# A change to a kernel

A Trainium2 kernel in raw Bass. Each change is traced through the code before it is run; then its result is given, and at the end why.

## The inputs

From the reference program:

~~~python
kernel_name = 'mk_perceiver_d1_seqx_r4_138c11'
~~~

The reference program's inputs, by name, type and shape:

~~~text
x: float32 [32, 64, 256]
ctx_1024: float32 [32, 1601, 256]
L0_xattn_Wq: float32 [256, 256]
L0_xattn_bq: float32 [256]
L0_xattn_Wk: float32 [256, 256]
L0_xattn_bk: float32 [256]
L0_xattn_Wv: float32 [256, 256]
L0_xattn_bv: float32 [256]
L0_xattn_Wp: float32 [256, 256]
L0_xattn_bp: float32 [256]
L0_attn_attn_circuit_params: float32 [16, 16]
L0_attn_ffn_circuit_params: float32 [16]
L0_attn_w1: float32 [1024, 16]
L0_attn_b1: float32 [1024]
L0_attn_w2: float32 [256, 1024]
L0_attn_b2: float32 [256]
L0_attn_gamma1: float32 [256]
L0_attn_beta1: float32 [256]
L0_attn_gamma2: float32 [256]
L0_attn_beta2: float32 [256]
L0_ffn_sg: float32 [704, 256]
L0_ffn_su: float32 [704, 256]
L0_ffn_sd: float32 [256, 704]
L0_ffn_rg: float32 [7, 704, 256]
L0_ffn_ru: float32 [7, 704, 256]
L0_ffn_rd: float32 [7, 256, 704]
L0_ffn_wr: float32 [7, 256]
L0_ffn_rb: float32 [7]
~~~

## The kernel

This version passes the check below. Parts that the changes do not touch are left out, as marked.

~~~python
import numpy as np
from contextlib import ExitStack
import concourse.bass as bass
from concourse import mybir
F32 = mybir.dt.float32
F32R = mybir.dt.float32r
ALU = mybir.AluOpType
ACT = mybir.ActivationFunctionType
AX = mybir.AxisListType
P = 128
B, SQ, D = 32, 64, 256
SK = 1601
H, HD = 16, 16
NC = D // P
PAIRS = H // 2
QK = 4
KQ = 402
SKP = QK * KQ
KLAST = SK - (QK - 1) * KQ
KT = -(-SK // P)
KTL = SK - (KT - 1) * P
TG = -(-KT // 4)
NT = B * SQ // P
# ... lines 24 to 29 stand in the diff
FC = FF // P
E, EI = 7, 704
EC = -(-EI // P)
NEXP = E + 1
TOK = B * SQ
GT = 4
NG = NT // GT
TWO_PI_PARTS = (6.28125, 1.93500518798828125e-3, 3.0199159819567e-7)
ROUND = 12582912.0
def rows_keys(t):
    return P if t < KT - 1 else KTL
def project_queries(nc, x, wq, bq, ident, q_scr):
    with ExitStack() as ctx:
        sb = lambda n, s, d=F32: ctx.enter_context(nc.sbuf_tensor(n, s, d))
        sem = lambda n: ctx.enter_context(nc.semaphore(n))
        x_sb = sb("q_x", [P, NT, D])
        wq_sb = sb("q_wq", [P, NC, D])
        bq_sb = sb("q_bq", [P, NC])
        id_sb = sb("q_id", [P, P])
# ... lines 49 to 53 left out
        xT = sb("q_xT", [P, NC, TOK])
        qT = sb("q_qT", [P, 2, 512])
        q_hi = sb("q_hi", [P, NC, TOK], F32R)
        q_lo = sb("q_lo", [P, NC, TOK], F32R)
        ps_t = ctx.enter_context(nc.psum_tensor("q_pst", [P, 2, 512], F32))
        ps_q = ctx.enter_context(nc.psum_tensor("q_psq", [P, 2, 512], F32))
        w_loaded, x_loaded, stored = sem("q_w_loaded"), sem("q_x_loaded"), sem("q_stored")
        stat_done, aggr_done, var_done, pow_set, pow_done, norm_done = (
            sem("q_stat"), sem("q_aggr"), sem("q_var"), sem("q_pset"), sem("q_pow"), sem("q_norm"))
        t_filled, t_copied, q_filled, q_biased, q_split = (
            sem("q_tf"), sem("q_tc"), sem("q_qf"), sem("q_qb"), sem("q_split"))
        block = ctx.enter_context(nc.Block())
        @block.sync
        def _(sp):
            sp.dma_start(x_sb[:], x.rearrange("t p d -> p t d")).then_inc(x_loaded, 16)
            sp.dma_start(wq_sb[:], wq).then_inc(w_loaded, 16)
# ... lines 70 to 77 stand in the diff
            nc.gpsimd.memset(expo[:], -0.5).then_inc(pow_set, 1)
            pool.wait_ge(pow_set, 1)
            pool.wait_ge(var_done, 1)
            nc.gpsimd.tensor_tensor(out=rstd[:], in0=vare[:], in1=expo[:], op=ALU.pow).then_inc(pow_done, 1)
        @block.vector
        def _(dve):
            dve.wait_ge(x_loaded, 16)
            for t in range(NT):
                nc.vector.bn_stats(out=stats[:, t, :], in_=x_sb[:, t, :]).then_inc(stat_done, 1)
            for t in range(NT):
                dve.wait_ge(stat_done, t + 1)
                nc.vector.bn_aggr(out=mv[:, t, :], in_=stats[:, t, :]).then_inc(aggr_done, 1)
            dve.wait_ge(aggr_done, NT)
            nc.vector.tensor_scalar(vare[:], mv[:, :, 1], EPS, None, ALU.add).then_inc(var_done, 1)
            dve.wait_ge(pow_done, 1)
            for t in range(NT):
                nc.vector.tensor_scalar(x_sb[:, t, :], x_sb[:, t, :], mv[:, t, 0:1], rstd[:, t:t + 1],
                                        ALU.subtract, ALU.mult).then_inc(norm_done, 1)
            for i in range(NC * NG):
# ... lines 97 to 100 left out
                nc.vector.tensor_scalar(qT[:, i % 2, :], ps_q[:, i % 2, :], bq_sb[:, m:m + 1], SCALE,
                                        ALU.add, ALU.mult).then_inc(q_biased, 1)
                dve.wait_ge(q_biased, i + 1)
                hi = q_hi[:, m, g * 512:(g + 1) * 512]
                nc.vector.tensor_copy(hi, qT[:, i % 2, :]).then_inc(q_split, 1)
                dve.wait_ge(q_split, 2 * i + 1)
                nc.vector.tensor_tensor(q_lo[:, m, g * 512:(g + 1) * 512], qT[:, i % 2, :], hi.bitcast(F32),
# ... lines 108 to 115 left out
        def _(pe):
            pe.wait_ge(w_loaded, 48)
            for g in range(NG):
                for k in range(NC):
# ... lines 120 to 123 left out
                    for j in range(GT):
                        mm = nc.tensor.transpose(ps_t[:, i % 2, j * P:(j + 1) * P],
                                                 x_sb[:, GT * g + j, k * P:(k + 1) * P], id_sb[:])
                    mm.then_inc(t_filled, 1)
            for g in range(NG):
                pe.wait_ge(t_copied, NC * (g + 1))
                for m in range(NC):
                    i = g * NC + m
                    if i >= 2:
                        pe.wait_ge(q_biased, i - 1)
                    for k in range(NC):
                        mm = nc.tensor.matmul(ps_q[:, i % 2, :], wq_sb[:, k, m * P:(m + 1) * P],
                                              xT[:, k, g * 512:(g + 1) * 512], start=(k == 0), stop=(k == NC - 1))
                    mm.then_inc(q_filled, 1)
def cross_attention(nc, ctxT, x, q_scr, wk, bk, wv, bv, wp, rows, ident, sel4, hmask, x1_scr):
    with ExitStack() as ctx:
        sb = lambda n, s, d=F32: ctx.enter_context(nc.sbuf_tensor(n, s, d))
        ps = lambda n, s: ctx.enter_context(nc.psum_tensor(n, s, F32))
# ... lines 142 to 148 stand in the diff
        w_raw = probs[:, 0, 0:2 * NC * D].rearrange("p (w k d) -> p w k d", w=2, k=NC)
        w_hi, w_lo = sb("a_whi", [P, 2, NC, D], F32R), sb("a_wlo", [P, 2, NC, D], F32R)
# ... lines 151 to 159 stand in the diff
        nmax = sb("a_nmax", [P, 2, PAIRS])
        esum = sb("a_esum", [P, 2, PAIRS, 2])
        rsum, rinv = sb("a_rsum", [P, PAIRS]), sb("a_rinv", [P, PAIRS])
        o_head = sb("a_oh", [P, PAIRS, HD])
        oT = sb("a_oT", [P, 2, P])
# ... lines 165 to 170 stand in the diff
        t_filled, t_copied_act, t_copied_dve = sem("a_tf"), sem("a_tca"), sem("a_tcd")
        o_filled, o_copied = sem("a_of"), sem("a_oc")
        sum_filled, sum_step, head_ready, hT_filled, hT_copied = (
            sem("a_suf"), sem("a_sus"), sem("a_hr"), sem("a_htf"), sem("a_htc"))
        y_filled, y_biased, x1_ready, x1_free = sem("a_yf"), sem("a_yb"), sem("a_x1r"), sem("a_x1f")
# ... lines 176 to 201 stand in the diff
            with sp.Fori(1, NT - 1) as it:
                body(it, False, False)
            body(NT - 1, False, True)
            sp.wait_ge(x1_ready, NT - 1)
            sp.dma_start(x_t[:], x[NT - 1]).then_inc(x_loaded, 16)
            sp.wait_ge(x1_ready, NT)
            sp.dma_start(x1_scr[NT - 1], x1_t[:]).then_inc(x1_free, 16)
            sp.wait_ge(x1_free, 16 * NT + 1)
        @block.gpsimd
        def _(pool):
            def split_ctx(n, s):
                pool.wait_ge(ctx_loaded, 16 * n + 16)
                nc.gpsimd.tensor_tensor(out=tick[:], in0=tick[:], in1=tick[:], op=ALU.mult).then_inc(ticked, 1)
                nc.gpsimd.tensor_copy(c_hi[:, s], raw[:]).then_inc(ctx_hi_done, 1)
                pool.wait_ge(ctx_hi_done, n + 1)
# ... lines 217 to 232 stand in the diff
            nc.gpsimd.tensor_copy(w_hi[:], w_raw).then_inc(w_split, 1)
            pool.wait_ge(w_split, 1)
            nc.gpsimd.tensor_tensor(out=w_lo[:], in0=w_raw, in1=w_hi[:].bitcast(F32), op=ALU.subtract).then_inc(w_split, 1)
            split_ctx(0, 0)
            spread_queries(0, 0)
            split_ctx(1, 1)
            def body(it, first, last):
                for b in range(2):
                    n = 2 * it + b
                    if not (last and b == 1):
                        if not (first and b == 0):
                            pool.wait_ge(s_filled, PAIRS * n)
                        spread_queries(n + 1, (b + 1) % 2)
                    if not last:
                        pool.wait_ge(kv_filled, STEPS * (n + 1))
# ... lines 248 to 253 left out
        def _(act):
# ... lines 255 to 257 left out
            def exponentials(g, b, p):
                act.wait_ge(max_ready, g + 1)
                pr = probs[:, p % 2, :].rearrange("p (b k) -> p b k", b=QK)
                bias = nmax[:, b, p:p + 1]
                nc.scalar.activation(pr[:, 0:QK - 1, :], ps_s[:, 0:QK - 1, 0:KQ], ACT.Exp, bias=bias,
                                     accum_out=esum[:, b, p, 0:1])
                nc.scalar.activation(pr[:, QK - 1, 0:KLAST], ps_s[:, QK - 1, 0:KLAST], ACT.Exp, bias=bias,
# ... lines 265 to 268 left out
            def body(it, first, last):
                for b in range(2):
                    for p in range(PAIRS):
                        g = PAIRS * (2 * it + b) + p
                        start = first and b == 0 and p == 0
# ... lines 274 to 277 left out
                        if not start:
                            copy_out(g - 1, b if p > 0 else 1 - b, (p - 1) % PAIRS)
            body(0, True, False)
            with act.Fori(1, NT - 1) as it:
                body(it, False, False)
            body(NT - 1, False, True)
            g = PAIRS * B - 1
            copy_tiles(g, 0)
            copy_tiles(g, 1)
            copy_out(g, 1, PAIRS - 1)
        @block.vector
        def _(dve):
            def row_max(g, b, p):
                dve.wait_ge(s_filled, g + 1)
# ... lines 292 to 306 stand in the diff
                        nc.vector.tensor_copy(v_sb[0:KTL, slot, t, :], ps_k[0:KTL, 0:D]).then_inc(kv_copied, 1)
            def copy_tiles(g, i):
                dve.wait_ge(t_filled, TG * g + i + 1)
                if i < TG - 1:
                    nc.vector.tensor_copy(pT[:, 4 * i:4 * i + 4, :], ps_t[:, i % 2, :].rearrange("p (t q) -> p t q", q=P)).then_inc(t_copied_dve, 1)
                else:
                    nc.vector.tensor_copy(pT[0:KTL, KT - 1, :], ps_t[0:KTL, i % 2, 0:P]).then_inc(t_copied_dve, 1)
            def normalise(n, b):
                dve.wait_ge(probs_ready, PAIRS * (n + 1))
                nc.vector.tensor_tensor(rsum[:], esum[:, b, :, 0], esum[:, b, :, 1], ALU.add).then_inc(sum_step, 1)
                dve.wait_ge(sum_step, 2 * n + 1)
                nc.vector.reciprocal(rinv[:], rsum[:]).then_inc(sum_step, 1)
                dve.wait_ge(sum_step, 2 * n + 2)
                dve.wait_ge(sum_filled, n + 1)
                for e in range(2):
                    r = slice(SQ * e, SQ * (e + 1))
                    last = nc.vector.tensor_tensor(
                        o_head[r, :, :], ps_k[r, 0:D].rearrange("p (j e d) -> p j e d", e=2, d=HD)[:, :, e, :],
                        rinv[r, :].unsqueeze(2).to_broadcast([SQ, PAIRS, HD]), ALU.mult)
                last.then_inc(head_ready, 1)
            def copy_heads(n, b):
                dve.wait_ge(hT_filled, n + 1)
                for e in range(2):
                    last = nc.vector.tensor_scalar(oT[:, e, SQ * b:SQ * (b + 1)], ps_k[:, SQ * e:SQ * (e + 1)],
                                                   bv_sb[:, e:e + 1], None, ALU.add)
                last.then_inc(hT_copied, 1)
            def residual(t):
                dve.wait_ge(y_filled, t + 1)
                nc.vector.tensor_tensor(y_t[:], ps_k[:, 0:D], bp_sb[:], ALU.add).then_inc(y_biased, 1)
                dve.wait_ge(y_biased, t + 1)
                dve.wait_ge(x_loaded, 16 * (t + 1))
                dve.wait_ge(x1_free, 16 * t + 1)
                nc.vector.tensor_tensor(x1_t[:], y_t[:], x_t[:], ALU.add).then_inc(x1_ready, 1)
            nc.vector.memset(x1_t[:], 0.0).then_inc(x1_free, 1)
            dve.wait_ge(const_loaded, 16 * 9)
            for s in range(STEPS):
                copy_step(0, 0, s)
            def body(it, first, last):
                for b in range(2):
                    n = 2 * it + b
                    ahead = not (last and b == 1)
                    behind = not (first and b == 0)
# ... lines 349 to 361 stand in the diff
                            copy_heads(n - 1, 1 - b)
                        if behind and p == 5 and b == 0:
                            residual(it - 1)
            body(0, True, False)
            with dve.Fori(1, NT - 1) as it:
                body(it, False, False)
            body(NT - 1, False, True)
            copy_tiles(PAIRS * B - 1, 2)
            copy_tiles(PAIRS * B - 1, 3)
            normalise(B - 1, 1)
            copy_heads(B - 1, 1)
            residual(NT - 1)
        @block.tensor
        def _(pe):
            def three(out, a, b, start, stop):
                nc.tensor.matmul(out, a[0], b[0], start=start, stop=False)
                nc.tensor.matmul(out, a[0], b[1], start=False, stop=False)
                return nc.tensor.matmul(out, a[1], b[0], start=False, stop=stop)
# ... lines 380 to 403 stand in the diff
                    r = rows_keys(t)
                    mm = nc.tensor.transpose(ps_t[0:r, i % 2, (t % 4) * P:(t % 4 + 1) * P],
                                             probs[:, p % 2, t * P:t * P + r], id_sb[:])
                mm.then_inc(t_filled, 1)
            def weigh(b, p, i):
                for t in range(4 * i, min(4 * i + 4, KT)):
                    r, c = rows_keys(t), 32 * (t % 4)
                    mm = nc.tensor.matmul(ps_o[c:c + 32, 0:P], v_sb[0:r, b, t, 32 * p:32 * p + 32], pT[0:r, t, :],
                                          start=(t < 4), stop=(t + 4 >= KT))
                return mm
            def sum_parts(n, b):
                pe.wait_ge(o_copied, PAIRS * (n + 1))
                for p in range(PAIRS):
                    mm = nc.tensor.matmul(ps_k[:, 32 * p:32 * p + 32], o_part[:, b, p, :], sel_sb[:], start=True, stop=True)
                mm.then_inc(sum_filled, 1)
            def turn_heads(n):
                pe.wait_ge(head_ready, n + 1)
                nc.tensor.transpose(ps_k[:, 0:P], o_head[:].rearrange("p j d -> p (j d)"), id_sb[:]).then_inc(hT_filled, 1)
            def project_out(t):
                pe.wait_ge(hT_copied, 2 * t + 2)
                for e in range(2):
                    mm = nc.tensor.matmul(ps_k[:, 0:D], oT[:, e, :], wp_sb[:, e, :], start=(e == 0), stop=(e == 1))
                mm.then_inc(y_filled, 1)
            def slot_tail(g, p, b, n, slot, steps):
                if g is not None:
                    if not isinstance(g, int) or g > 0:
# ... lines 430 to 436 stand in the diff
                    if not isinstance(g, int) or g > 0:
                        pe.wait_ge(o_copied, g)
                    weigh(b, p, 0)
                    turn(p, 2)
# ... lines 441 to 447 stand in the diff
                    weigh(b, p, 2)
                    weigh(b, p, 3).then_inc(o_filled, 1)
            pe.wait_ge(const_loaded, 16 * 9)
            pe.wait_ge(w_split, 2)
            pe.wait_ge(ctx_split, 1)
            for s in range(STEPS):
                step(0, 0, s)
            def body(it, first, last):
                for b in range(2):
                    n = 2 * it + b
                    ahead = not (last and b == 1)
                    behind = not (first and b == 0)
                    pe.wait_ge(bd_ready, n + 1)
                    pe.wait_ge(kv_copied, STEPS * (n + 1))
                    if ahead:
# ... lines 463 to 473 stand in the diff
                            pe.wait_ge(hT_copied, n)
                        if behind and p == 6 and b == 0:
                            pe.wait_ge(y_biased, it)
# ... lines 477 to 483 stand in the diff
                            turn_heads(n - 1)
                        if behind and p == 5 and b == 0:
                            project_out(it - 1)
            body(0, True, False)
            with pe.Fori(1, NT - 1) as it:
# ... lines 489 to 495 stand in the diff
class Chain:
    def __init__(self, eng, sem):
        self.eng, self.sem, self.n = eng, sem, 0
    def __call__(self, ins):
        self.n += 1
        ins.then_inc(self.sem, 1)
        return self.n
    def wait(self, n=None):
        self.eng.wait_ge(self.sem, self.n if n is None else n)
def circuit_ffn(nc, x1_scr, rows, w1, b1, w2, wr, rb, ident, x2_scr, x3_scr, mix_scr):
    with ExitStack() as ctx:
        sb = lambda n, s, d=F32: ctx.enter_context(nc.sbuf_tensor(n, s, d))
        ps = lambda n, s: ctx.enter_context(nc.psum_tensor(n, s, F32))
        sem = lambda n: ctx.enter_context(nc.semaphore(n))
        x1, a, t, c = (sb(f"f_{n}", [P, NT, D]) for n in ("x1", "a", "t", "c"))
        row = sb("f_rows", [P, 6, D])
# ... lines 512 to 515 left out
        w1_sb, b1_sb, w2_sb = sb("f_w1", [16, FF]), sb("f_b1", [P, FC]), sb("f_w2", [P, FC, D])
        wr_sb, rb_sb, id_sb = sb("f_wr", [P, NC, E]), sb("f_rb", [P, E]), sb("f_id", [P, P])
# ... lines 518 to 522 left out
        loaded, stored = sem("f_ld"), sem("f_st")
        dv, var_done, pow_done, angle_ready, sin_done, x3_ready = sem("f_dv"), sem("f_vd"), sem("f_pd"), sem("f_ar"), sem("f_sd"), sem("f_x3r")
        qt_filled, qt_copied, h_filled, h_copied, f_filled, f_added = sem("f_qf"), sem("f_qc"), sem("f_hf"), sem("f_hc"), sem("f_ff"), sem("f_fa")
        xt_filled, xt_copied, l_filled, exp_in, exp_done, mix_ready = sem("f_xf"), sem("f_xc"), sem("f_lf"), sem("f_ei"), sem("f_ed"), sem("f_mr")
        q_ready, x2_ready = sem("f_qr"), sem("f_x2r")
# ... lines 528 to 530 left out
        def _(sp):
            for dst, src in ((x1[:], x1_scr.rearrange("t p d -> p t d")), (row[:], rows), (w1_sb[:], w1), (b1_sb[:], b1),
                             (w2_sb[:], w2), (wr_sb[:], wr), (rb_sb[:], rb), (id_sb[:], ident)):
                sp.dma_start(dst, src).then_inc(loaded, 16)
            sp.wait_ge(x2_ready, 1)
            sp.dma_start(x2_scr.rearrange("t p d -> p t d"), x1[:]).then_inc(stored, 16)
            sp.wait_ge(x3_ready, 1)
            sp.dma_start(x3_scr.rearrange("t p d -> p t d"), a[:]).then_inc(stored, 16)
            sp.wait_ge(mix_ready, 1)
            sp.dma_start(mix_scr, mix[:]).then_inc(stored, 16)
            sp.wait_ge(stored, 48)
# ... lines 542 to 549 left out
        def _(dve):
# ... lines 551 to 555 left out
            def bc(r, n=NT):
                return row[:, r, :].unsqueeze(1).to_broadcast([P, n, D])
            def layer_norm(dst, src):
                for i in range(NT):
                    ch(nc.vector.bn_stats(out=stats[:, i, :], in_=src[:, i, :]))
# ... lines 561 to 567 left out
                for i in range(NT):
                    ch(nc.vector.tensor_scalar(dst[:, i, :], src[:, i, :], mv[:, i, 0:1], rstd[:, i:i + 1], ALU.subtract, ALU.mult))
                ch.wait()
            def angle(dst, src, tmp):
                v(nc.vector.tensor_scalar(tmp, src, 1.0 / (2.0 * np.pi), ROUND, ALU.mult, ALU.add))
                v(nc.vector.tensor_scalar(tmp, tmp, ROUND, None, ALU.subtract))
                v(nc.vector.scalar_tensor_tensor(out=dst, in0=tmp, scalar=-TWO_PI_PARTS[0], in1=src, op0=ALU.mult, op1=ALU.add))
                v(nc.vector.scalar_tensor_tensor(out=dst, in0=tmp, scalar=-TWO_PI_PARTS[1], in1=dst, op0=ALU.mult, op1=ALU.add))
                v(nc.vector.scalar_tensor_tensor(out=dst, in0=tmp, scalar=-TWO_PI_PARTS[2], in1=dst, op0=ALU.mult, op1=ALU.add))
                nc.vector.scalar_tensor_tensor(out=dst, in0=dst, scalar=-1.0, in1=dst, op0=ALU.mult, op1=ALU.max).then_inc(angle_ready, 1)
            def cumprod(z):
                for j in range(1, 16):
                    v(nc.vector.tensor_tensor(z[:, :, j], z[:, :, j], z[:, :, j - 1], ALU.mult))
            v(nc.vector.memset(half_pi[:], float(np.pi / 2)))
# ... lines 582 to 589 left out
            v(nc.vector.tensor_tensor(a[:], a[:], bc(G1), ALU.mult))
# ... lines 591 to 599 left out
            for g in range(NG):
                dve.wait_ge(qt_filled, g + 1)
                nc.vector.tensor_copy(qT[:], ps_q[:]).then_inc(qt_copied, 1)
                for j in range(GT):
                    i = g * GT + j
                    dve.wait_ge(f_filled, i + 1)
                    nc.vector.tensor_tensor(c[:, i, :], ps_f[:, i % 2, 0:D], t[:, i, :], ALU.add).then_inc(f_added, 1)
            dve.wait_ge(f_added, NT)
            layer_norm(a, c)
            v(nc.vector.tensor_tensor(a[:], a[:], bc(G2), ALU.mult))
# ... lines 610 to 621 left out
            bt = lambda z, n=E: z.unsqueeze(2).to_broadcast([P, NT, n])
            v(nc.vector.tensor_tensor(lg[:], ps_l[:, 0:NT * E].rearrange("p (t e) -> p t e", e=E), rb_sb[:].unsqueeze(1).to_broadcast([P, NT, E]), ALU.add))
# ... lines 624 to 628 left out
            v(nc.vector.tensor_tensor(pr[:], pr[:], bt(tiny[:]), ALU.mult))
# ... lines 630 to 637 left out
            v(nc.vector.tensor_tensor(pr[:], pr[:], rank[:], ALU.mult))
# ... lines 639 to 641 left out
            v(nc.vector.tensor_tensor(mix[:, :, 1:], pr[:], bt(tiny[:]), ALU.mult))
# ... lines 643 to 660 left out
        def _(pe):
            pe.wait_ge(loaded, 16 * 8)
            pe.wait_ge(q_ready, 1)
            for g in range(NG):
                if g > 0:
                    pe.wait_ge(qt_copied, g)
                for j in range(GT):
                    mm = nc.tensor.transpose(ps_q[:, j * P:(j + 1) * P], qt[:, g * GT + j, :], id_sb[:])
                mm.then_inc(qt_filled, 1)
# ... lines 670 to 676 left out
                for j in range(GT):
# ... lines 678 to 680 left out
                    for m in range(FC):
                        mm = nc.tensor.matmul(ps_f[:, i % 2, 0:D], hT[:, m, j * P:(j + 1) * P], w2_sb[:, m, :], start=(m == 0), stop=(m == FC - 1))
                    mm.then_inc(f_filled, 1)
            pe.wait_ge(x3_ready, 1)
            for i in range(NT):
                if i >= 2:
                    pe.wait_ge(xt_copied, i - 1)
                for k in range(NC):
                    mm = nc.tensor.transpose(ps_x[:, i % 2, k * P:(k + 1) * P], a[:, i, k * P:(k + 1) * P], id_sb[:])
                mm.then_inc(xt_filled, 1)
                pe.wait_ge(xt_copied, i + 1)
                for k in range(NC):
                    mm = nc.tensor.matmul(ps_l[:, i * E:(i + 1) * E], xT[:, i % 2, k, :], wr_sb[:, k, :], start=(k == 0), stop=(k == NC - 1))
                mm.then_inc(l_filled, 1)
def experts(nc, x2_scr, x3_scr, mix_scr, wg, wu, wd, ident, out):
    with ExitStack() as ctx:
        sb = lambda n, s, d=F32: ctx.enter_context(nc.sbuf_tensor(n, s, d))
        ps = lambda n, s: ctx.enter_context(nc.psum_tensor(n, s, F32))
        sem = lambda n: ctx.enter_context(nc.semaphore(n))
        IP = EC * P
        tick = sb("e_tick", [P, 1])
        ticked = sem("e_tk")
        acc, xr, mix, id_sb = sb("e_acc", [P, NT, D]), sb("e_x", [P, D]), sb("e_mix", [P, NT, NEXP]), sb("e_id", [P, P])
        x_hi, x_lo = sb("e_xhi", [P, NC, TOK], F32R), sb("e_xlo", [P, NC, TOK], F32R)
        g_raw, u_raw, d_raw = sb("e_gr", [P, NC, IP]), sb("e_ur", [P, NC, IP]), sb("e_dr", [P, EC, D])
        g_hi, g_lo, u_hi, u_lo = (sb(f"e_{n}", [P, NC, IP], F32R) for n in ("gh", "gl", "uh", "ul"))
        d_hi, d_lo = (sb(f"e_{n}", [P, EC, D], F32R) for n in ("dh", "dl"))
# ... lines 708 to 710 left out
        loaded, x_loaded, w_loaded, stored = sem("e_ld"), sem("e_xl"), sem("e_wl"), sem("e_st")
        xt_filled, x_split, w_hi_done, w_split = sem("e_xf"), sem("e_xs"), sem("e_wh"), sem("e_ws")
        g_filled, g_done, h_done, h_hi_done, h_split = sem("e_gf"), sem("e_gd"), sem("e_hd"), sem("e_hhd"), sem("e_hs")
        y_filled, y_added = sem("e_yf"), sem("e_ya")
# ... lines 715 to 718 left out
        def _(sp):
            sp.dma_start(id_sb[:], ident).then_inc(loaded, 16)
# ... lines 721 to 726 left out
            def load(e):
                for dst, src in ((g_raw, wg), (u_raw, wu), (d_raw, wd)):
                    sp.dma_start(dst[:], src[bass.ds(e, 1)].rearrange("a p k i -> p (a k) i")).then_inc(w_loaded, 16)
# ... lines 730 to 734 left out
            sp.dma_start(out.rearrange("t p d -> p t d"), acc[:]).then_inc(stored, 16)
            sp.wait_ge(stored, 16)
        @block.gpsimd
        def _(pool):
            def split(e):
                pool.wait_ge(w_loaded, 16 * WG * (e + 1))
                if not isinstance(e, int) or e > 0:
                    pool.wait_ge(y_filled, NT * e)
                nc.gpsimd.tensor_tensor(out=tick[:], in0=tick[:], in1=tick[:], op=ALU.mult).then_inc(ticked, 1)
                for raw_w, hi in ((g_raw, g_hi), (u_raw, u_hi), (d_raw, d_hi)):
                    nc.gpsimd.tensor_copy(hi[:], raw_w[:]).then_inc(w_hi_done, 1)
                for i, (raw_w, hi, lo) in enumerate(((g_raw, g_hi, g_lo), (u_raw, u_hi, u_lo), (d_raw, d_hi, d_lo))):
                    pool.wait_ge(w_hi_done, WG * e + i + 1)
                    nc.gpsimd.tensor_tensor(out=lo[:], in0=raw_w[:], in1=hi[:].bitcast(F32), op=ALU.subtract).then_inc(w_split, 1)
# ... lines 749 to 754 left out
        def _(dve):
            dve.wait_ge(loaded, 48)
            for t in range(NT):
                dve.wait_ge(xt_filled, t + 1)
                src = ps_x[:, t % 2, 0:NC * P].rearrange("p (k t) -> p k t", k=NC)
                hi = x_hi[:, :, t * P:(t + 1) * P]
                nc.vector.tensor_copy(hi, src).then_inc(x_split, 1)
                dve.wait_ge(x_split, 2 * t + 1)
                nc.vector.tensor_tensor(x_lo[:, :, t * P:(t + 1) * P], src, hi.bitcast(F32), ALU.subtract).then_inc(x_split, 1)
            def body(e, first):
                for g in range(NG):
                    for c in range(EC):
                        i = PER * e + EC * g + c
                        dve.wait_ge(g_done, i + 1)
                        if c == 0 and not (first and g == 0):
                            dve.wait_ge(y_filled, NT * e + GT * g)
                        nc.vector.tensor_tensor(h[:, c % 2, :], ps_u[:, c % 2, :], act_g[:, c % 2, :], ALU.mult).then_inc(h_done, 1)
# ... lines 772 to 775 left out
                    for j in range(GT):
                        t = GT * g + j
                        dve.wait_ge(y_filled, NT * e + t + 1)
                        nc.vector.scalar_tensor_tensor(out=acc[:, t, :], in0=ps_y[:, t % 2, 0:D], scalar=mix_e(e, t),
                                                       in1=acc[:, t, :], op0=ALU.mult, op1=ALU.add).then_inc(y_added, 1)
            def mix_e(e, t):
                return mix[:, t, bass.ds(e, 1)]
# ... lines 783 to 786 left out
        def _(act):
            def body(e):
                for g in range(NG):
                    for c in range(EC):
                        i = PER * e + EC * g + c
                        act.wait_ge(g_filled, i + 1)
                        if not (isinstance(i, int) and i < 2):
# ... lines 794 to 799 left out
        def _(pe):
            def three(out, a, b, start, stop):
                nc.tensor.matmul(out, a[0], b[0], start=start, stop=False)
                nc.tensor.matmul(out, a[0], b[1], start=False, stop=False)
                return nc.tensor.matmul(out, a[1], b[0], start=False, stop=stop)
            pe.wait_ge(loaded, 48)
            for t in range(NT):
# ... lines 807 to 809 left out
                for k in range(NC):
                    mm = nc.tensor.transpose(ps_x[:, t % 2, k * P:(k + 1) * P], xr[:, k * P:(k + 1) * P], id_sb[:])
                mm.then_inc(xt_filled, 1)
            pe.wait_ge(x_split, 2 * NT)
            def body(e, first):
                pe.wait_ge(w_split, WG * (e + 1))
                for g in range(NG):
                    cols = slice(g * 512, (g + 1) * 512)
                    for c in range(EC):
                        i = PER * e + EC * g + c
                        if not (isinstance(i, int) and i < 2):
                            pe.wait_ge(h_done, i - 1)
                        for bank, w in ((ps_g, (g_hi, g_lo)), (ps_u, (u_hi, u_lo))):
                            for k in range(NC):
                                mm = three(bank[:, c % 2, :], [z[:, k, c * P:(c + 1) * P] for z in w],
                                           [z[:, k, cols] for z in (x_hi, x_lo)], k == 0, k == NC - 1)
                        mm.then_inc(g_filled, 1)
                    pe.wait_ge(h_split, PER * e + EC * (g + 1))
                    for j in range(GT):
                        t = GT * g + j
                        if not (first and t < 2):
                            pe.wait_ge(y_added, NT * e + t - 1)
                        for c in range(EC):
                            mm = three(ps_y[:, t % 2, 0:D], [z[:, c, j * P:(j + 1) * P] for z in (h_hi, h_lo)],
                                       [z[:, c, :] for z in (d_hi, d_lo)], c == 0, c == EC - 1)
                        mm.then_inc(y_filled, 1)
            body(0, True)
            with pe.Fori(1, NEXP) as e:
                body(e, False)
# ... lines 839 to 845 stand in the diff
    cross_attention(nc, ins["ctxT"], ins["x"], q_scr, ins["wk"], ins["bk"], ins["wv"], ins["bv"], ins["wp"],
                    ins["rows"], ins["ident"], ins["sel4"], ins["hmask"], x1_scr)
    circuit_ffn(nc, x1_scr, ins["rows"], ins["w1"], ins["b1"], ins["w2"], ins["wr"], ins["rb"], ins["ident"],
                x2_scr, x3_scr, mix_scr)
    experts(nc, x2_scr, x3_scr, mix_scr, ins["wg"], ins["wu"], ins["wd"], ins["ident"], out)
def kernel(**inputs):
    import concourse.bacc as bacc
    from concourse.bass_utils import run_bass_kernel_spmd as run
    a = {k: np.asarray(v) for k, v in inputs.items()}
    chunked = lambda m: np.ascontiguousarray(m.reshape(m.shape[0] // P, P, -1).transpose(1, 0, 2))
    wide = lambda r: np.broadcast_to(r, (P,) + r.shape)
    ctx = a["ctx_1024"]
    ctx = np.concatenate([ctx, np.repeat(ctx[:, -1:], SKP - SK, axis=1)], axis=1)
    heads = lambda v: v.reshape(PAIRS, 2, HD, *v.shape[1:]).swapaxes(0, 1).reshape(2, P, *v.shape[1:])
    pad = EC * P - EI
    def up(shared, routed):
        w = np.concatenate([shared[None], routed]).transpose(0, 2, 1)
        w = np.pad(w, ((0, 0), (0, 0), (0, pad)))
        return w.reshape(NEXP, NC, P, EC * P).transpose(0, 2, 1, 3)
    wd = np.concatenate([a["L0_ffn_sd"][None], a["L0_ffn_rd"]]).transpose(0, 2, 1)
    wd = np.pad(wd, ((0, 0), (0, pad), (0, 0))).reshape(NEXP, EC, P, D).transpose(0, 2, 1, 3)
    data = {
        "x": a["x"].reshape(NT, P, D),
        "ctxT": ctx.transpose(0, 2, 1).reshape(B, NC, P, SKP).transpose(0, 2, 1, 3),
        "wq": chunked(a["L0_xattn_Wq"].T), "bq": a["L0_xattn_bq"].reshape(NC, P).T,
        "wk": chunked(a["L0_xattn_Wk"].T), "bk": a["L0_xattn_bk"].reshape(NC, P).T,
        "wv": chunked(a["L0_xattn_Wv"].T), "bv": heads(a["L0_xattn_bv"]).T,
        "wp": heads(np.ascontiguousarray(a["L0_xattn_Wp"].T)).transpose(1, 0, 2),
        "rows": wide(np.stack([a["L0_xattn_bp"], a["L0_attn_gamma1"], a["L0_attn_beta1"], a["L0_attn_b2"],
                               a["L0_attn_gamma2"], a["L0_attn_beta2"]])),
        "w1": a["L0_attn_w1"].T, "b1": a["L0_attn_b1"].reshape(FC, P).T, "w2": chunked(a["L0_attn_w2"].T),
        "wr": chunked(a["L0_ffn_wr"].T), "rb": wide(a["L0_ffn_rb"]),
# ... lines 878 to 884 stand in the diff
    for name in data:
        data[name] = np.ascontiguousarray(data[name])
        ins[name] = nc.dram_tensor("in_" + name, data[name].shape, mybir.dt.from_np(data[name].dtype), kind="ExternalInput").ap()
    out = nc.dram_tensor("out", (NT, P, D), F32, kind="ExternalOutput").ap()
    build(nc, ins, out)
    r = run(nc, [{"in_" + k: v for k, v in data.items()}], core_ids=[0])
    return r.results[0]["out"].reshape(B, SQ, D)
~~~

## The check

Each version is built for the chip and then run in the instruction-level simulator with its race detector on. The run must end, and the outputs must be finite and agree with the reference within bounds. A version can fail by a data race, a semaphore race, a deadlock, NaN or inf, wrong values, a read of memory that it has not written, or a refusal by the build. The simulator fills memory that was never written with NaN and refuses most reads of bytes that still belong to an earlier tile.

## Change 1, to the kernel above

~~~diff
--- before.py
+++ after.py
@@ -24,6 +24,13 @@
 KSTEPS = NC * QK
 VSTEPS = -(-KT // 2)
 STEPS = KSTEPS + VSTEPS
+V_ORDER = [("v", 2 * i) for i in range(VSTEPS)]
+K_ORDER = [("k", i // QK, i % QK) for i in range(KSTEPS)]
+STEP_ORDER = V_ORDER[0:3] + K_ORDER[0:QK] + V_ORDER[3:] + K_ORDER[QK:]
+PAIR_STEPS = [(None, 0), (1, 2), (3, 4), (5, 6), (7, 8), (9, 10), (11, 12), (13, 14)]
+HALF = PAIRS // NC
+STACK = 3 * 32
+COPIES = 16 * 3 * HALF
 SCALE = float(HD) ** 0.5
 EPS = 1e-5
 FF = 1024
@@ -70,8 +77,8 @@
             sp.dma_start(bq_sb[:], bq).then_inc(w_loaded, 16)
             sp.dma_start(id_sb[:], ident).then_inc(w_loaded, 16)
             sp.wait_ge(q_split, 2 * NC * NG)
-            sp.dma_start(q_scr[:, 0], q_hi[:].bitcast(F32)).then_inc(stored, 16)
-            sp.dma_start(q_scr[:, 1], q_lo[:].bitcast(F32)).then_inc(stored, 16)
+            sp.dma_start(q_scr[0].rearrange("(m p) t -> p m t", p=P), q_hi[:].bitcast(F32)).then_inc(stored, 16)
+            sp.dma_start(q_scr[1].rearrange("(m p) t -> p m t", p=P), q_lo[:].bitcast(F32)).then_inc(stored, 16)
             sp.wait_ge(stored, 32)
         @block.gpsimd
         def _(pool):
@@ -142,7 +149,8 @@
         sem = lambda n: ctx.enter_context(nc.semaphore(n))
         raw = sb("a_raw", [P, NC, SKP])
         c_hi, c_lo = sb("a_chi", [P, 2, NC, SKP], F32R), sb("a_clo", [P, 2, NC, SKP], F32R)
-        k_hi, k_lo = sb("a_khi", [P, 2, NC, SKP], F32R), sb("a_klo", [P, 2, NC, SKP], F32R)
+        k_hi, k_lo = sb("a_khi", [P, SKP], F32R), sb("a_klo", [P, SKP], F32R)
+        k_st = sb("a_kst", [STACK, PAIRS, SKP], F32R)
         v_sb = sb("a_v", [P, 2, KT, D])
         probs = sb("a_probs", [P, 2, SKP])
         pT = sb("a_pT", [P, KT, P])
@@ -151,9 +159,9 @@
         bk_sb, bv_sb = sb("a_bk", [P, NC]), sb("a_bv", [P, 2])
         wp_sb = sb("a_wp", [P, 2, D])
         bp_sb = sb("a_bp", [P, D])
-        id_sb, sel_sb, hm_sb = sb("a_id", [P, P]), sb("a_sel", [P, 32]), sb("a_hm", [P, 8])
-        q_sb = sb("a_q", [P, 2, NC, SQ])
-        bd_hi, bd_lo = sb("a_bdhi", [P, 2, NC, 8 * SQ], F32R), sb("a_bdlo", [P, 2, NC, 8 * SQ], F32R)
+        id_sb, sel_sb, hm_sb = sb("a_id", [P, P]), sb("a_sel", [P, 32]), sb("a_hm", [STACK, 2])
+        q_sb = sb("a_q", [STACK, PAIRS, SQ])
+        bd = sb("a_bd", [STACK, 2, PAIRS, P], F32R)
         o_part = sb("a_op", [P, 2, PAIRS, P])
         tick = sb("a_tick", [P, 1])
         ticked = sem("a_tk")
@@ -165,6 +173,7 @@
         x_t, y_t, x1_t = sb("a_x", [P, D]), sb("a_y", [P, D]), sb("a_x1", [P, D])
         ps_s, ps_t, ps_o, ps_k = ps("a_pss", [P, QK, 512]), ps("a_pst", [P, 2, 512]), ps("a_pso", [P, 512]), ps("a_psk", [P, 512])
         const_loaded, ctx_loaded, q_loaded, x_loaded = sem("a_cl"), sem("a_ctxl"), sem("a_ql"), sem("a_xl")
+        stacked = [sem("a_st0"), sem("a_st1")]
         w_split, ctx_hi_done, ctx_split, bd_ready = sem("a_ws"), sem("a_ch"), sem("a_cs"), sem("a_bd")
         kv_filled, k_hi_done, kv_copied = sem("a_kvf"), sem("a_khd"), sem("a_kvc")
         s_filled, max_ready, probs_ready = sem("a_sf"), sem("a_mr"), sem("a_pr")
@@ -176,26 +185,43 @@
         block = ctx.enter_context(nc.Block())
         @block.sync
         def _(sp):
+            def load_queries(n):
+                for i, part in enumerate((0, 0, 1)):
+                    src = q_scr[part, :, bass.ds(n * SQ, SQ)].rearrange("(p r) t -> r p t", r=32)
+                    sp.dma_start(q_sb[32 * i:32 * i + 32], src).then_inc(q_loaded, 16)
+            def stack_keys(m):
+                for j in range(HALF):
+                    for i, part in enumerate((k_hi, k_lo, k_hi)):
+                        sp.dma_start(k_st[32 * i:32 * i + 32, HALF * m + j, :].bitcast(F32),
+                                     part[32 * j:32 * j + 32, :].bitcast(F32)).then_inc(stacked[m], 16)
             sp.dma_start(w_raw[:, 0], wk).then_inc(const_loaded, 16)
             sp.dma_start(w_raw[:, 1], wv).then_inc(const_loaded, 16)
             sp.dma_start(raw[:], ctxT[0]).then_inc(ctx_loaded, 16)
-            sp.dma_start(q_sb[:], q_scr[:, :, :, 0:SQ]).then_inc(q_loaded, 16)
+            load_queries(0)
             for dst, src in ((bk_sb[:], bk), (bv_sb[:], bv), (wp_sb[:], wp), (bp_sb[:], rows[:, 0]),
                              (id_sb[:], ident), (sel_sb[:], sel4), (hm_sb[:], hmask)):
                 sp.dma_start(dst, src).then_inc(const_loaded, 16)
             sp.wait_ge(ctx_split, 1)
             sp.dma_start(raw[:], ctxT[1]).then_inc(ctx_loaded, 16)
+            sp.wait_ge(kv_copied, STEP_ORDER.index(("k", 0, QK - 1)) + 1)
+            stack_keys(0)
             def body(it, first, last):
                 for b in range(2):
                     n = 2 * it + b
+                    sp.wait_ge(kv_copied, STEPS * (n + 1))
+                    stack_keys(1)
                     if not (last and b == 1):
                         sp.wait_ge(bd_ready, n + 1)
-                        sp.dma_start(q_sb[:], q_scr[:, :, :, bass.ds((n + 1) * SQ, SQ)]).then_inc(q_loaded, 16)
+                        load_queries(n + 1)
                     if not last:
                         sp.wait_ge(ctx_split, n + 2)
                         sp.dma_start(raw[:], ctxT[bass.ds(n + 2, 1)].rearrange("a p k s -> p (a k) s")).then_inc(ctx_loaded, 16)
                     if b == 0 and not first:
                         sp.dma_start(x_t[:], x[bass.ds(it - 1, 1)].rearrange("a p d -> (a p) d")).then_inc(x_loaded, 16)
+                    if not (last and b == 1):
+                        sp.wait_ge(kv_copied, STEPS * (n + 1) + STEP_ORDER.index(("k", 0, QK - 1)) + 1)
+                        stack_keys(0)
+                    if b == 0 and not first:
                         sp.wait_ge(x1_ready, it)
                         sp.dma_start(x1_scr[bass.ds(it - 1, 1)].rearrange("a p d -> (a p) d"), x1_t[:]).then_inc(x1_free, 16)
             body(0, True, False)
@@ -217,16 +243,12 @@
                 nc.gpsimd.tensor_tensor(out=c_lo[:, s], in0=raw[:], in1=c_hi[:, s].bitcast(F32),
                                         op=ALU.subtract).then_inc(ctx_split, 1)
             def spread_queries(n, s):
-                pool.wait_ge(q_loaded, 16 * n + 16)
-                for part, dst in ((0, bd_hi), (1, bd_lo)):
-                    for m in range(NC):
-                        last = nc.gpsimd.tensor_tensor(
-                            out=dst[:, s, m, :].rearrange("p (h q) -> p h q", h=8),
-                            in0=q_sb[:, part, m, :].unsqueeze(1).to_broadcast([P, 8, SQ]),
-                            in1=hm_sb[:].unsqueeze(2).to_broadcast([P, 8, SQ]), op=ALU.mult)
-                        if part == 0 or m == 0:
-                            continue
-                        last.then_inc(bd_ready, 1)
+                pool.wait_ge(q_loaded, 48 * n + 48)
+                nc.gpsimd.tensor_tensor(
+                    out=bd[:, s].rearrange("r p (h q) -> r p h q", h=2),
+                    in0=q_sb[:].unsqueeze(2).to_broadcast([STACK, PAIRS, 2, SQ]),
+                    in1=hm_sb[:].unsqueeze(1).unsqueeze(3).to_broadcast([STACK, PAIRS, 2, SQ]),
+                    op=ALU.mult).then_inc(bd_ready, 1)
             nc.gpsimd.memset(tick[:], 0.0).then_inc(ticked, 1)
             pool.wait_ge(ticked, 1)
             pool.wait_ge(const_loaded, 16 * 9)
@@ -292,15 +314,20 @@
                 nc.vector.tensor_reduce(nmax[:, b, p:p + 1], ps_s[:, :, 0:KQ], AX.XY, ALU.max, negate=True).then_inc(max_ready, 1)
             def copy_step(n, slot, s):
                 dve.wait_ge(kv_filled, STEPS * n + s + 1)
-                if s < KSTEPS:
-                    m, q = s // QK, s % QK
-                    hi, lo = (t[:, slot, m, q * KQ:(q + 1) * KQ] for t in (k_hi, k_lo))
+                kind, *at = STEP_ORDER[s]
+                if kind == "k":
+                    m, q = at
+                    if q == 0 and m == 1:
+                        dve.wait_ge(stacked[0], COPIES * (n + 1))
+                    if q == 0 and m == 0 and not (isinstance(n, int) and n == 0):
+                        dve.wait_ge(stacked[1], COPIES * n)
+                    hi, lo = (t[:, q * KQ:(q + 1) * KQ] for t in (k_hi, k_lo))
                     nc.vector.tensor_scalar(hi, ps_k[:, 0:KQ], bk_sb[:, m:m + 1], None, ALU.add).then_inc(k_hi_done, 1)
-                    dve.wait_ge(k_hi_done, KSTEPS * n + s + 1)
+                    dve.wait_ge(k_hi_done, KSTEPS * n + QK * m + q + 1)
                     nc.vector.scalar_tensor_tensor(out=lo, in0=ps_k[:, 0:KQ], scalar=bk_sb[:, m:m + 1], in1=hi.bitcast(F32),
                                                    op0=ALU.add, op1=ALU.subtract).then_inc(kv_copied, 1)
                 else:
-                    t = 2 * (s - KSTEPS)
+                    t = at[0]
                     if t < KT - 1:
                         nc.vector.tensor_copy(v_sb[:, slot, t:t + 2, :], ps_k[:].rearrange("p (t d) -> p t d", t=2)).then_inc(kv_copied, 1)
                     else:
@@ -349,13 +376,14 @@
                     for p in range(PAIRS):
                         g = PAIRS * n + p
                         row_max(g, b, p)
-                        if ahead:
-                            copy_step(n + 1, 1 - b, 2 * p)
+                        steps = PAIR_STEPS[p] if ahead else (None, None)
+                        if steps[0] is not None:
+                            copy_step(n + 1, 1 - b, steps[0])
                         if behind or p > 0:
                             copy_tiles(g - 1, 2)
                             copy_tiles(g - 1, 3)
-                        if ahead and 2 * p + 1 < STEPS:
-                            copy_step(n + 1, 1 - b, 2 * p + 1)
+                        if steps[1] is not None:
+                            copy_step(n + 1, 1 - b, steps[1])
                         if behind and p == 1:
                             normalise(n - 1, 1 - b)
                         if behind and p == 3:
@@ -380,24 +408,23 @@
             def step(n, slot, s, after=None):
                 if not isinstance(n, int) or STEPS * n + s > 0:
                     pe.wait_ge(kv_copied, STEPS * n + s)
-                if s < KSTEPS:
-                    m, q = s // QK, s % QK
+                kind, *at = STEP_ORDER[s]
+                if kind == "k":
+                    m, q = at
                     for k in range(NC):
                         mm = three(ps_k[:, 0:KQ], [w[:, 0, k, m * P:(m + 1) * P] for w in (w_hi, w_lo)],
                                    [c[:, slot, k, q * KQ:(q + 1) * KQ] for c in (c_hi, c_lo)], k == 0, k == NC - 1)
                 else:
-                    for t in range(2 * (s - KSTEPS), min(2 * (s - KSTEPS) + 2, KT)):
+                    for t in range(at[0], min(at[0] + 2, KT)):
                         r = rows_keys(t)
                         for k in range(NC):
                             mm = three(ps_k[0:r, (t % 2) * D:(t % 2 + 1) * D],
                                        [c[:, slot, k, t * P:t * P + r] for c in (c_hi, c_lo)],
                                        [w[:, 1, k, :] for w in (w_hi, w_lo)], k == 0, k == NC - 1)
                 mm.then_inc(kv_filled, 1)
-            def scores(g, b, p):
-                m, j = p // 4, p % 4
+            def scores(b, p):
                 for q in range(QK):
-                    mm = three(ps_s[:, q, 0:KQ], [w[:, b, m, j * P:(j + 1) * P] for w in (bd_hi, bd_lo)],
-                               [k[:, b, m, q * KQ:(q + 1) * KQ] for k in (k_hi, k_lo)], True, True)
+                    mm = nc.tensor.matmul(ps_s[:, q, 0:KQ], bd[:, b, p, :], k_st[:, p, q * KQ:(q + 1) * KQ], start=True, stop=True)
                 mm.then_inc(s_filled, 1)
             def turn(p, i):
                 for t in range(4 * i, min(4 * i + 4, KT)):
@@ -430,7 +457,7 @@
                         pe.wait_ge(t_copied_dve, 2 * g)
                     turn(p, 0)
                     turn(p, 1)
-                if steps:
+                if steps[0] is not None:
                     step(n, slot, steps[0])
                 if g is not None:
                     pe.wait_ge(t_copied_act, 2 * g + 1)
@@ -441,7 +468,7 @@
                     pe.wait_ge(t_copied_act, 2 * g + 2)
                     weigh(b, p, 1)
                     turn(p, 3)
-                if len(steps) > 1:
+                if steps[1] is not None:
                     step(n, slot, steps[1])
                 if g is not None:
                     pe.wait_ge(t_copied_dve, 2 * g + 2)
@@ -463,11 +490,13 @@
                         pe.wait_ge(ctx_split, n + 2)
                     for p in range(PAIRS):
                         g = PAIRS * n + p
+                        if p % HALF == 0:
+                            pe.wait_ge(stacked[p // HALF], COPIES * (n + 1))
                         if behind or p > 0:
                             pe.wait_ge(probs_ready, g)
-                        scores(g, b, p)
+                        scores(b, p)
                         before = g - 1 if behind or p > 0 else None
-                        steps = [s for s in (2 * p, 2 * p + 1) if ahead and s < STEPS]
+                        steps = PAIR_STEPS[p] if ahead else (None, None)
                         if behind and p == 2:
                             pe.wait_ge(head_ready, n)
                         if behind and p == 4:
@@ -477,7 +506,7 @@
                         slot_tail(before, (p - 1) % PAIRS, b if p > 0 else 1 - b, n + 1, 1 - b, steps)
                         if behind and p in (1, 3) or (behind and p == 5 and b == 0):
                             if ahead:
-                                pe.wait_ge(kv_copied, STEPS * (n + 1) + 2 * p + 2)
+                                pe.wait_ge(kv_copied, STEPS * (n + 1) + steps[-1] + 1)
                         if behind and p == 1:
                             sum_parts(n - 1, 1 - b)
                         if behind and p == 3:
@@ -489,7 +518,7 @@
                 body(it, False, False)
             body(NT - 1, False, True)
             pe.wait_ge(probs_ready, PAIRS * B)
-            slot_tail(PAIRS * B - 1, PAIRS - 1, 1, None, 0, [])
+            slot_tail(PAIRS * B - 1, PAIRS - 1, 1, None, 0, (None, None))
             sum_parts(B - 1, 1)
             turn_heads(B - 1)
             project_out(NT - 1)
@@ -839,7 +868,7 @@
 def build(nc, ins, out):
     def scratch(name, shape):
         return nc.dram_tensor(name, shape, F32, kind="Internal").ap()
-    q_scr = scratch("q_scr", [P, 2, NC, TOK])
+    q_scr = scratch("q_scr", [2, D, TOK])
     x1_scr, x2_scr, x3_scr = (scratch(n, [NT, P, D]) for n in ("x1_scr", "x2_scr", "x3_scr"))
     mix_scr = scratch("mix_scr", [P, NT, NEXP])
     project_queries(nc, ins["x"], ins["wq"], ins["bq"], ins["ident"], q_scr)
@@ -878,7 +907,7 @@
         "wg": up(a["L0_ffn_sg"], a["L0_ffn_rg"]), "wu": up(a["L0_ffn_su"], a["L0_ffn_ru"]), "wd": wd,
         "ident": np.eye(P, dtype=np.float32),
         "sel4": np.tile(np.eye(32, dtype=np.float32), (4, 1)),
-        "hmask": np.repeat(np.eye(8, dtype=np.float32), HD, axis=0),
+        "hmask": np.tile(np.repeat(np.eye(2, dtype=np.float32), HD, axis=0), (3, 1)),
     }
     nc = bacc.Bacc("TRN2", target_bir_lowering=False, num_devices=1)
     ins = {}
~~~

### Trace

1. The diff in order.
 - Constants: V_ORDER, K_ORDER, STEP_ORDER, PAIR_STEPS, HALF=4, STACK=96, COPIES=192.
 - project_queries: q_scr is stored as [2, D, TOK].
 - cross_attention buffers: k_hi/k_lo become single [128,1608]. k_st is [96,8,1608], hm_sb [96,2], q_sb [96,8,64] and bd [96,2,8,128].
 - Two semaphores `stacked`.
 - SP: load_queries (3 DMAs), stack_keys (12 DMAs), and new waits on kv_copied.
 - Pool: spread_queries becomes one instruction, with q_loaded waits of 48n+48.
 - DVE: copy_step follows STEP_ORDER and waits on `stacked`.
 - PE: step, scores (one matmul per q), slot_tail and body.
 - build shape of q_scr; host hmask [96,2].

2. Order tables. KT=13, VSTEPS=7, KSTEPS=8, STEPS=15. STEP_ORDER positions 0-2 are tiles 0,2,4, 3-6 are K m=0, 7-10 are tiles 6,8,10,12, and 11-14 are K m=1. `STEP_ORDER.index(("k", 0, QK - 1)) + 1` is 7. PAIR_STEPS covers 0..14 once, in order, so kv_filled and kv_copied still total 15 per batch.

3. Space, in bytes per partition: raw 12864, c 51456, k_hi+k_lo 12864, k_st 51456, v 26624, probs 12864, pT 6656, w 8192. These make 182976. Then id+sel+hm+bk+bv 664, wp+bp 3072, q 2048, bd 8192, o_part 8192, tick+nmax+esum+rsum+rinv 260, o_head+oT 1536, x/y/x1 3072. The total is 210012, against about 208 KiB. It fits with about 2,800 to spare; small alignment padding does not use that up.

4. Is the stacked product the same sum? The q source `"(p r) t -> r p t", r=32` puts channel 32·pair+r at row r. Rows 0-31 and 32-63 hold q_hi, rows 64-95 q_lo. The `(k_hi, k_lo, k_hi)` stack copies partitions 32j..32j+31 into pair 4m+j. The contraction gives qhi·khi + qhi·klo + qlo·khi, the old three terms. hmask rows 0-15 select head 0 and rows 16-31 head 1, three times over. Column h·64+q matches the old row order of ps_s. The values agree.

5. Operand legality. Stationary [96,128] and moving [96,402] both start at partition 0, and the output of 402 fp32 is within one bank. The Pool tensor_tensor has three free dims (8,2,64), which the 3-D patterns that the Trainium skill's page "DVE: scalar operands, raw-bit mode, write accounting and state across instructions" names for this form admit; Pool sees only SBUF. The DMAs bitcast both sides to F32. The skill's "DMA: Bandwidth & Descriptors" says a float32r destination always casts and that casting needs GpSimd; the bitcasts on source and destination avoid a cast on SP. A matmul now reads as F32R bytes that a DMA placed as F32. They are copies of values DVE wrote with F32R output, so the numbers are rounded. Whether a builder check looks at the producing instruction's dtype is not stated, and is left as residual risk.

6. k_hi is single: can K m=1 overwrite it before stack_keys(0) has read it? DVE at m=1, q=0 runs `dve.wait_ge(stacked[0], COPIES * (n + 1))`. Batch 0: 192, exactly the 12 DMAs issued after kv_copied≥7. For m=0 of batch n the wait is stacked[1]≥192n, which means batches 0..n-1 are finished. Batch 0 needs none. Steps q=1..3 follow q=0 on DVE. k_hi_done target 8n+4m+q+1 runs 1..8 in issue order. Closed.

7. k_st is single too: stack_keys(0) for n+1 overwrites pairs 0-3 while scores of batch n may read them. SP waits for kv_copied≥15(n+1)+7. Step 6 is copied by DVE in slot p=3, after row_max(3) waited for s_filled≥8n+4. Scores 0-3 are therefore complete. stack_keys(1) for n+1 waits for 15(n+2), reached at p=7 after row_max(7). The other direction: PE waits `stacked[p // HALF]` at p=0 and p=4 for 192(n+1).

8. Could those counts be met by other increments? A second round on stacked[0] is issued only after DVE step 6 of the next batch, which follows DVE's own full wait of 192(n+1) and PE's at p=0. On stacked[1] the next round follows row_max(7), later than PE's p=4 wait and DVE's m=0 wait. All waits use the full total, as needed when several DMAs share a semaphore. q_loaded: three DMAs, full 48(n+1); the next loads follow bd_ready≥n+1, which also frees q_sb.

9. v_sb: V steps now come first. In slot p=0 of batch n, PE still weighs pair 7 of batch n-1 from slot 1-b, the very slot the V steps fill. Does step 0 overwrite it? PAIR_STEPS[0] is (None,0), so PE runs weigh(0), weigh(1), turn(3), then step 0, then weigh(2), weigh(3). DVE writes tiles 0 and 1 after kv_filled of step 0. "TensorE: Matmul & The Clock Gate" says matmuls start and complete in program order, so weigh(0), the only reader of tiles 0-3 here, is done. Step 1 is in slot p=1, after weigh(3). That ordering protects the remaining tiles.

10. ps_k sharing. At p=1 the wait is steps[-1]+1=3, at p=3 it is 7, at p=5 it is 11: each is the last step issued. Then sum_parts, turn_heads, project_out; waits on head_ready, hT_copied, y_biased stand before the next slot's steps at p=2, 4, 6. DVE runs normalise after steps[1] in the same order. At p=0 DVE does tiles 2, tiles 3, then step 0, matching PE's turn(2), turn(3), step 0.

11. Deadlock, prologue: SP passes ctx_split≥1, then kv_copied≥7, and issues stack_keys(0). DVE reaches position 11, waits for 192 and gets it. Then kv_copied=15, and SP's body(0) issues stack_keys(1).
 Middle trip, n=2·it: SP needs kv_copied 15(n+1), bd_ready n+1 and ctx_split n+2. The last comes from Pool's body n-1, whose context load SP issued in its own body n-1. The x_t load precedes the p=3 wait, and stack_keys(0) precedes `x1_ready, it`, which arrives at p=5. DVE's p=6 wait is for DMAs already issued. No cycle.
 Last, n=31: SP waits for 480 and stacks m=1, nothing ahead. PE ends with (None, None), so step is never called with n=None.

12. x_t and x1_t: x load for it-1 still comes after the previous trip's x1_ready wait. DVE still waits for x1_free before rewriting x1_t. bd slot reuse keeps s_filled≥8n before spread_queries(n+1). Raw reuse keeps ctx_split. q_scr is written and waited for (32) before the next phase; k_st padding columns come from K columns computed from padded context. Nothing unwritten is read.

13. Weighing. The riskiest new access is DVE's early write of v_sb tiles 0-1, closed by the kv_filled wait behind weigh(0). Next is the single k_st, closed by the 15(n+1)+7 wait behind row_max(3). What remains is the narrow SBUF margin and an unseen builder rule on F32R operands that a DMA filled. No fault follows from the printed lines; a pass is expected.

Verdict before the run: it passes the check (chance of passing: 82 in 100).

### Result

The version passed the check.

## Why change 1 passed

A near version failed with a data race:

~~~text
RaceCondition: Single-core race (core 0)
WRITE(a_v) without proper synchronization with prior op READ(a_v) which is PE instruction #539, but this WRITE is only synchronized with PE instructions through #538.
Prior Instruction I-2765 :  PE Matmult wait:S[a_oc]>=7 out=[dt.float32@a_pso_set:[[512, 32], [1, 128]]] in=[dt.float32@a_pT_set:[[1664, 128], [1, 128]], dt.float32@a_v_set+224:[[6656, 128], [1, 32]]] start_tensor_calc=True stop_tensor_calc=False tile_size=(128, 32) tile_position=(0, 0) 
Current Instruction I-1409 : DVE TensorCopy wait:S[a_kvf]>=31 out=[dt.float32@a_v_set:[[6656, 128], [1, 512]]] in=[dt.float32@a_psk_set:[[512, 128], [1, 512]]]  update:S[a_kvc]++1
~~~

From that version to this one (the hunks that bear on the fault; 4 others are left out):

~~~diff
--- before.py
+++ after.py
@@ -27,6 +27,6 @@
 V_ORDER = [("v", 2 * i) for i in range(VSTEPS)]
 K_ORDER = [("k", i // QK, i % QK) for i in range(KSTEPS)]
-STEP_ORDER = V_ORDER[0:4] + K_ORDER[0:QK] + V_ORDER[4:] + K_ORDER[QK:]
-PAIR_STEPS = [[0, 1], [2, 3], [4, 5], [6, 7], [8, 9], [10], [11, 12], [13, 14]]
+STEP_ORDER = V_ORDER[0:3] + K_ORDER[0:QK] + V_ORDER[3:] + K_ORDER[QK:]
+PAIR_STEPS = [(None, 0), (1, 2), (3, 4), (5, 6), (7, 8), (9, 10), (11, 12), (13, 14)]
 HALF = PAIRS // NC
 STACK = 3 * 32
@@ -380,11 +377,11 @@
                         g = PAIRS * n + p
                         row_max(g, b, p)
-                        steps = PAIR_STEPS[p] if ahead else []
-                        if steps:
+                        steps = PAIR_STEPS[p] if ahead else (None, None)
+                        if steps[0] is not None:
                             copy_step(n + 1, 1 - b, steps[0])
                         if behind or p > 0:
                             copy_tiles(g - 1, 2)
                             copy_tiles(g - 1, 3)
-                        if len(steps) > 1:
+                        if steps[1] is not None:
                             copy_step(n + 1, 1 - b, steps[1])
                         if behind and p == 1:
@@ -461,5 +458,5 @@
                     turn(p, 0)
                     turn(p, 1)
-                if steps:
+                if steps[0] is not None:
                     step(n, slot, steps[0])
                 if g is not None:
@@ -472,5 +469,5 @@
                     weigh(b, p, 1)
                     turn(p, 3)
-                if len(steps) > 1:
+                if steps[1] is not None:
                     step(n, slot, steps[1])
                 if g is not None:
~~~

The place where it could most easily have broken is `v_sb`. In slot p=0 of batch n, PE still weighs pair 7 of batch n-1 from slot 1-b, and V step 0 refills tiles 0 and 1 of that slot.

`PAIR_STEPS[0]` is now `(None, 0)`. PE therefore issues `weigh(b, p, 0)`, the last reader of tiles 0-3, before step 0. DVE's copy waits for that step's `kv_filled`. The deciding rule comes from the TensorE skill page: matmuls complete in program order, so the increment covers the earlier weigh. Step 1 follows in slot p=1, behind `weigh(b, p, 3)`.

The near version had `[0, 1]`, so step 0 ran before `weigh(b, p, 0)`. Its message fits: `S[a_kvf]>=31` is 15·2+0+1, step 0 of batch 2, writing slot 0. The reader, at `a_v_set+224` (32·7) with `S[a_oc]>=7`, is pair 7 of batch 0 on tile 0. It is PE #539, while the write was synchronized only through #538, likely step 0's last matmul.

In the kernel before the change, steps 0 to 7 were K steps. V steps began at s=8, in slot p=4, after those weighs.

SP needs no `s_filled` wait before it refills `k_st`: the `kv_copied` values it awaits come after `row_max` of pairs 3 and 7.

The trace in hindsight. The forecast was right. Step 9 decided it: it names pair 7 in slot 1-b and the order "weigh(0), weigh(1), turn(3), then step 0", which is the order the near version lacked. The recount of step 3 gives 210012 bytes, about 2,800 below the limit of about 212,800, and the waits 192(n+1), 3, 7, 11 and 480 hold.

Step 5 leaned on a guess: the 3-D form it cites is described for the Vector engine, not for Pool. Steps 11 and 12 rest partly on left-out Pool lines, where the later context splits are issued.

The pass settles the doubts about SBUF space and about a builder rule on F32R operands filled by DMA, for build and simulator. A chip run of this version was not run.

To carry over. When a reordering moves an early write into a double-buffered slot, find the last reader of exactly those bytes on the producing engine, and check that it is issued before the matmul whose semaphore releases the overwriting copy.
